# A change to a kernel

A Trainium2 kernel in raw Bass. Each change is traced through the code before it is run; then its result is given, and at the end why.

## The inputs

From the reference program:

~~~python
kernel_name = 'mk_audio_tower_d4_tok_aud1d512_r4_2a2860'
~~~

The reference program's inputs, by name, type and shape:

~~~text
x: float32 [64, 4000]
L0_attn_in_proj_w: float32 [3, 512, 128]
L0_attn_conv_w: float32 [3, 256, 4]
L0_attn_conv_b: float32 [3, 256]
L0_attn_x_proj_w: float32 [3, 64, 256]
L0_attn_dt_proj_w: float32 [3, 256, 32]
L0_attn_dt_proj_b: float32 [3, 256]
L0_attn_A_log: float32 [3, 256, 16]
L0_attn_D_param: float32 [3, 256]
L0_attn_out_proj_w: float32 [3, 128, 256]
L0_attn_ln_g: float32 [3, 128]
L0_attn_ln_b: float32 [3, 128]
L0_attn_lstm_w_ih: float32 [2, 256, 128]
L0_attn_lstm_w_hh: float32 [2, 256, 64]
L0_attn_lstm_b_ih: float32 [2, 256]
L0_attn_lstm_b_hh: float32 [2, 256]
L0_attn_fusion_w: float32 [128, 256]
L0_attn_fusion_b: float32 [128]
L0_ffn_switch_w: float32 [16, 128]
L0_ffn_switch_b: float32 [16]
L0_ffn_expert_w: float32 [16, 128, 128]
L0_ffn_expert_b: float32 [16, 128]
L1_attn_w_qkv: float32 [128, 384]
L1_attn_b_qkv: float32 [384]
L1_attn_w_proj: float32 [128, 128]
L1_attn_b_proj: float32 [128]
L1_ffn_ln1_g: float32 [128]
L1_ffn_ln1_b: float32 [128]
L1_ffn_Wr: float32 [128, 64]
L1_ffn_codebook: float32 [64, 64]
L1_ffn_W1: float32 [64, 128, 512]
L1_ffn_b1: float32 [64, 512]
L1_ffn_W2: float32 [64, 512, 128]
L1_ffn_b2: float32 [64, 128]
L1_ffn_Ws1: float32 [128, 256]
L1_ffn_bs1: float32 [256]
L1_ffn_Ws2: float32 [256, 128]
L1_ffn_bs2: float32 [128]
L1_ffn_ffln_g: float32 [128]
L1_ffn_ffln_b: float32 [128]
L1_ffn_Wf1: float32 [128, 512]
L1_ffn_bf1: float32 [512]
L1_ffn_Wf2: float32 [512, 128]
L1_ffn_bf2: float32 [128]
L2_attn_L_param: float32 [128, 64]
L2_attn_P_left: float32 [128, 64, 2]
L2_attn_P_right: float32 [128, 2, 64]
L2_attn_B: float32 [128, 64]
L2_attn_C: float32 [128, 64]
L2_attn_D: float32 [128]
L2_attn_log_dt: float32 [128, 1]
L2_ffn_Ws: float32 [128, 8]
L2_ffn_bs: float32 [8]
L2_ffn_W1: float32 [8, 128, 512]
L2_ffn_b1: float32 [8, 512]
L2_ffn_W2: float32 [8, 512, 128]
L2_ffn_b2: float32 [8, 128]
L3_attn_Wq: float32 [128, 128]
L3_attn_Wk: float32 [128, 128]
L3_attn_Wv: float32 [128, 128]
L3_ffn_router_w: float32 [128, 8]
L3_ffn_router_b: float32 [8]
L3_ffn_Wi: float32 [8, 128, 512]
L3_ffn_Wh: float32 [8, 128, 512]
L3_ffn_b: float32 [8, 512]
L3_ffn_Wo: float32 [8, 128, 128]
L3_ffn_bo: float32 [8, 128]
~~~

## The kernel

This version passes the check below. Parts that the changes do not touch are left out, as marked.

~~~python
import concourse.bass as bass
from concourse import mybir
from contextlib import ExitStack, contextmanager
import numpy as np
F32 = mybir.dt.float32
BF16 = mybir.dt.bfloat16
F16 = mybir.dt.float16
I32 = mybir.dt.int32
U32 = mybir.dt.uint32
ALU = mybir.AluOpType
ACT = mybir.ActivationFunctionType
AX = mybir.AxisListType
NB = 64
S = 33
# ... lines 15 to 24 left out
class Chain:
    def __init__(self, eng, sem):
        self.eng, self.sem, self.n, self.at = eng, sem, 0, None
    def __call__(self, ins):
        ins.then_inc(self.sem, 1)
        self.n += 1
        self.eng.wait_ge(self.sem, self.n if self.at is None else self.at + self.n)
# ... lines 32 to 38 left out
        self.at = None
        self.n = start + count * per
class Hold:
    def __init__(self, eng, passed):
        self.eng, self.passed = eng, passed
    def __call__(self, sem, value):
        self.eng.wait_ge(sem, value)
# ... lines 46 to 51 left out
def sbuf(nc, ctx, name, shape, dt=F32):
    return ctx.enter_context(nc.sbuf_tensor(unique(nc, name), shape, dt))
def psum(nc, ctx, name, shape, dt=F32):
# ... lines 55 to 59 left out
def stage(nc, names):
    Retired.entered += 1
    number = Retired.entered
    held = ExitStack()
    sems = [held.enter_context(nc.semaphore(unique(nc, n))) for n in names.split()]
    yield sems
    for s in sems:
        nc.gpsimd.sem_clear(s)
    for last, old in [r for r in Retired.waiting if r[0] < number]:
        old.close()
    Retired.waiting = [r for r in Retired.waiting if r[0] >= number] + [(Retired.entered, held)]
# ... lines 71 to 78 left out
LNU = [424, 424, 424, 420, 420]
# ... lines 80 to 85 left out
def layernorm(nc, cst, src, dst, gain=None, shift=None, fetch=()):
    with ExitStack() as ctx:
# ... lines 88 to 91 left out
        rstd = sbuf(nc, ctx, "rstd", [128, n, LNU[0]], F32)
        (centered, copied, squared_act, squared_dve, var_ready, logged, rstd_ready, scaled, shifted, fetched) = ctx.enter_context(
            stage(nc, "centered copied squared_act squared_dve var_ready logged rstd_ready scaled shifted fetched"))
# ... lines 95 to 112 left out
        def _(pe):
            def center(c):
                nc.tensor.matmul(cen(c), cst["cen"], part(src, c), start=True, stop=True).then_inc(centered, 1)
            def var(c):
# ... lines 117 to 123 left out
            var(0)
            center(3)
            var(1)
            center(4)
            for c in range(2, n):
                var(c)
# ... lines 130 to 132 left out
        def _(act):
            def square(c):
                act.wait_ge(centered, c + 1)
                nc.scalar.activation(squares(c), cen(c), ACT.Square).then_inc(squared_act, 1)
            def root(c):
                act.wait_ge(var_ready, c + 1)
                r = rstd[:, c, 0:LNU[c]]
                nc.scalar.activation(r, var_ps[:, c % 3, 0:LNU[c]], ACT.Ln, bias=cst["eps"]).then_inc(logged, 1)
                act.wait_ge(logged, c + 1)
                nc.scalar.activation(r, r, ACT.Exp, scale=-0.5).then_inc(rstd_ready, 1)
            nc.scalar.preload_act_table_set("natural_log_exp_and_others")
# ... lines 144 to 150 left out
        def _(dve):
# ... lines 152 to 156 left out
            def scale(c):
                dve.wait_ge(rstd_ready, c + 1)
                d, x, r = part(dst, c), cen(c), rstd[:, c, 0:LNU[c]]
                if gain is None:
# ... lines 161 to 169 left out
def layernorm_twice(nc, cst, src, once, twice, gain, shift, cols, fetch):
    with ExitStack() as ctx:
# ... lines 172 to 175 left out
        rstd = sbuf(nc, ctx, "rstd", [128, n, 2, LNU[0]], F32)
        eps2 = sbuf(nc, ctx, "eps2", [128, 1], F32)
        (cols_loaded, eps2_set, centered, copied, squared_act, squared_dve, var_ready, logged, logged_twice, rstd_ready, scaled,
         scaled_twice, shifted, fetched) = ctx.enter_context(
            stage(nc, "cols_loaded eps2_set centered copied squared_act squared_dve var_ready logged logged_twice rstd_ready scaled "
# ... lines 181 to 199 left out
        def _(pe):
            def center(c):
                nc.tensor.matmul(cen(c), cst["cen"], part(src, c), start=True, stop=True).then_inc(centered, 1)
            def var(c):
# ... lines 204 to 210 left out
            var(0)
            center(3)
            var(1)
            center(4)
            for c in range(2, n):
                var(c)
# ... lines 217 to 219 left out
        def _(act):
            def square(c):
                act.wait_ge(centered, c + 1)
                nc.scalar.activation(squares(c), cen(c), ACT.Square).then_inc(squared_act, 1)
            def root(c):
                act.wait_ge(var_ready, c + 1)
                v, r = var_ps[:, c % 3, 0:LNU[c]], rstd[:, c, :, 0:LNU[c]]
                nc.scalar.activation(r[:, 0, :], v, ACT.Ln, bias=cst["eps"]).then_inc(logged, 1)
                nc.scalar.activation(r[:, 1, :], v, ACT.Ln, scale=1.0 + EPS, bias=eps2[:, :]).then_inc(logged_twice, 1)
                act.wait_ge(logged, c + 1)
                act.wait_ge(logged_twice, c + 1)
                nc.scalar.activation(r, r, ACT.Exp, scale=-0.5).then_inc(rstd_ready, 1)
            nc.scalar.preload_act_table_set("natural_log_exp_and_others")
# ... lines 233 to 243 left out
        def _(dve):
# ... lines 245 to 249 left out
            def scale(c):
                dve.wait_ge(rstd_ready, c + 1)
                r = rstd[:, c, :, 0:LNU[c]]
# ... lines 253 to 262 left out
def tokenize(nc, cst, constants, mdct_dram, frames_dram, hT):
    with ExitStack() as ctx:
# ... lines 265 to 269 left out
        (mdct_loaded, const_loaded, framed, kept, blanked) = ctx.enter_context(stage(nc, "mdct_loaded const_loaded framed kept blanked"))
        loaded = ctx.enter_context(stage(nc, " ".join(f"loaded{c}" for c in range(NCH))))
# ... lines 272 to 314 left out
SQ = 13
SEQS = [13, 13, 13, 13, 12]
NSC = len(SEQS)
SCW = SQ * S
NI = NL * NSC
LAST = NI - NSC
# ... lines 321 to 327 stand in the diff
    l, c = j // NSC, j % NSC
    return l, c * SCW, SEQS[c] * S
def by_seq(ap):
    return ap.rearrange("p (b s) -> p b s", s=S)
def mamba_lstm(nc, cst, w_dram, cw_dram, lstm_dram, xn, m, hT, norm):
    with ExitStack() as ctx:
        def sb(name, shape, dt=F32):
            return sbuf(nc, ctx, name, shape, dt)
        w = sb("w", [128, NL, MWID])
        cw = sb("cw", [128, DCV, DIN])
        norm([(w[:, 0, :], w_dram[0]), (cw[:, :, :], cw_dram[0].unsqueeze(0).broadcast_to([128, DCV, DIN]))])
        wt = sb("wt", [128, 2, DCV, DIN])
        diag = sb("diag", [128, NL, 2, 128])
# ... lines 341 to 357 stand in the diff
        var = sb("var", [128, SCW])
        rstd = sb("rstd", [128, SCW])
        Bs = sb("Bs", [128, NBS, BG, SCW])
        Cs = sb("Cs", [128, NBS, BG, SCW])
        dBu = sb("dBu", [128, 2, 2 * SCW])
        hst = sb("hst", [128, HR, 2 * SCW])
# ... lines 364 to 374 left out
        bc_rows = nc.dram_tensor(unique(nc, "bc_rows"), [3, 2 * DST, SCW], F32, kind="Internal").ap()
        dA = psum(nc, ctx, "dA", [128, 2, 2 * BANK], F32)
        py = psum(nc, ctx, "py", [128, 2, BANK], F32)
        side = psum(nc, ctx, "side", [128, BANK], F32)
        gate_ps = psum(nc, ctx, "gate_ps", [128, BANK], F32)
        pre = gate_ps[:, 0:4 * NB].rearrange("p (g b) -> p g b", b=NB)
        act3 = gate_ps[:, 4 * NB:7 * NB].rearrange("p (g b) -> p g b", b=NB)
        (w_loaded, cw_loaded, l_loaded, l_zeroed, ones_set, edge_set, built_first, built, chain, x_ready, u_raw, z_ready, z_raw, u_gated,
# ... lines 383 to 390 stand in the diff
            stage(nc, "wop_ready wop_kept cent_ready cent_kept sq_ready var_ready var_kept var_logged rstd_ready m_scaled m_done"))
        (diag_ready, bias_set, lw_ready, gates_ready, half_set, tanhed, gated, prods_ready, c_ready, tc_ready, r_ready, hs_kept, fused, fused_added) = ctx.enter_context(
            stage(nc, "diag_ready bias_set lw_ready gates_ready half_set tanhed gated prods_ready c_ready tc_ready r_ready hs_kept fused fused_added"))
        b_loaded = ctx.enter_context(stage(nc, " ".join(f"b_loaded{k}" for k in range(NBS))))
        c_loaded = ctx.enter_context(stage(nc, " ".join(f"c_loaded{k}" for k in range(NBS))))
        block = ctx.enter_context(nc.Block())
        def W(l, name, a=0, n=None):
            at, width = MW[name]
            return w[:, l, at + a:at + (width if n is None else a + n)]
        def source(j):
            l, at, n = item(j)
# ... lines 402 to 404 left out
        def bank(j, what):
            if j == 0 and what in ("d0", "d1"):
                return py[:, int(what[1]), :]
            if j < 2 and what in ("x1", "z0"):
                return py[:, 0 if what == "x1" else 1, :]
            return gate_ps[:, :] if j < 2 and what == "z1" else side[:, :]
        @block.sync
        def _(sp):
# ... lines 413 to 419 left out
            def store(j):
                l, at, n = item(j)
                sp.wait_ge(xd_done, j + 1)
                sp.dma_start(bc_rows[j % 3, :, 0:n], xd[DTR:DTR + 2 * DST, j % 2, 0:n]).then_inc(rows_stored, 16)
            def rows(j, first, k):
                l, at, n = item(j)
# ... lines 426 to 435 left out
            for j in range(NI):
                l, at, n = item(j)
# ... lines 438 to 452 left out
        def _(pe):
            def mm(out, weight, moving, **kw):
                return nc.tensor.matmul(out, weight, moving, **kw)
            def project(j, k):
                l, at, n = item(j)
                if k == 3 or k == 5:
                    h = (k - 3) // 2
                    if h == 0:
# ... lines 461 to 464 left out
                        elif j >= 1:
# ... lines 466 to 470 left out
                        if j >= 2:
                            pe.wait_ge(d_read, 2 * j)
                    elif j == 1:
                        pe.wait_ge(d_read, 1)
                    elif j >= 2:
                        pe.wait_ge(u_raw, 2 * j - 3)
                    for r in range(DCV):
                        if j == 0 and h == 0:
                            pe.wait_ge(built_first, r + 1)
                        o = by_seq(bank(j, f"x{h}")[:, 0:n])[:, :, r:S]
# ... lines 481 to 483 left out
                if k == 7 or k == 8:
                    h = k - 7
                    if j == 1:
                        if h == 0:
                            pe.wait_ge(d_read, 2)
                        else:
                            pe.wait_ge(z_gated, 1)
                    elif j >= 2:
# ... lines 492 to 495 left out
                    mm(bank(j, f"z{h}")[:, 0:n], W(l, "wi", DIN + h * 128, 128), source(j), start=True,
# ... lines 497 to 504 left out
            def delta(j, h):
                l, at, n = item(j)
                if h == 0:
# ... lines 508 to 511 left out
                    if j >= 3:
                        pe.wait_ge(var_kept, j - 2)
                elif j == 0:
                    pe.wait_ge(z_gated, 1)
                else:
                    pe.wait_ge(d_read, 2 * j + 1)
                mm(bank(j, f"d{h}")[:, 0:n], W(l, "dw", h * 128, 128)[0:DTR + 2 * DST + 1, :], xd[:, j % 2, 0:n],
                   start=True, stop=True).then_inc(d_ready, 1)
            def back(j, k):
                l, at, n = item(j)
                if k == 12:
                    pe.wait_ge(xd_done, min(j + 4, NI))
                    pe.wait_ge(d_read, 2 * min(j + 3, NI))
                    if j >= 1:
                        pe.wait_ge(var_kept, j)
# ... lines 527 to 563 left out
            def fuse(c):
                l, at, n = item(LAST + c)
# ... lines 566 to 569 left out
                elif c >= 1:
# ... lines 571 to 575 left out
            def add(g):
                j, k = g // DST, g % DST
                l, at, n = item(j)
# ... lines 579 to 598 left out
            for g in range(NI * DST):
# ... lines 600 to 604 left out
                if (k == 6 or k == (2 if j else 3)) and j < LSTM_ITEMS:
# ... lines 606 to 610 left out
                elif j >= 1:
                    back(j - 1, k)
                elif k in (12, 15):
# ... lines 614 to 616 left out
                if k == 14 and j + 1 < LSTM_ITEMS:
# ... lines 618 to 624 left out
        def _(act):
            a = nc.scalar.activation
            link = Chain(act, chain)
            def opened(j):
                l, at, n = item(j)
                for h in range(2):
                    act.wait_ge(x_ready, 2 * j + h + 1)
                    last = a(u[:, j, h, 0:n], bank(j, f"x{h}")[:, 0:n], ACT.Silu, bias=W(l, "cb", h, 1))
                last.then_inc(u_gated, 1)
                for h in range(2):
                    act.wait_ge(z_ready, 2 * j + h + 1)
                    last = a(sz[:, j, h, 0:n], bank(j, f"z{h}")[:, 0:n], ACT.Silu)
                last.then_inc(z_gated, 1)
            def project(j, k):
                l, at, n = item(j)
                b = j % 2
                if k == 7 or k == 8:
                    h = k - 7
                    if h == 0 and j >= 2:
                        act.wait_ge(y_added, DST * (j - 2) + 1)
                        act.wait_ge(du_done, j - 1)
                    act.wait_ge(x_ready, 2 * j + h + 1)
                    a(u[:, b, h, 0:n], side[:, 0:n], ACT.Identity, bias=W(l, "cb", h, 1)).then_inc(u_raw, 1)
# ... lines 648 to 651 left out
                    a(sz[:, j % 3, 0, 0:n], side[:, 0:n], ACT.Copy).then_inc(z_raw, 1)
                if k == 11:
                    nc.scalar.preload_act_table_set("silu_and_others")
                    act.wait_ge(u_raw, 2 * j - 2)
                    a(u[:, b, :, 0:n], u[:, b, :, 0:n], ACT.Silu).then_inc(u_gated, 1)
                    act.wait_ge(z_raw, j - 1)
# ... lines 658 to 664 stand in the diff
                        act.wait_ge(rows_stored, 16 * (j - 1))
                        act.wait_ge(d_ready, 2 * (j - 1))
                    a(xd[0:64, b, 0:n], side[0:64, 0:n], ACT.Copy).then_inc(xd_done, 1)
            def delta(j, k):
                l, at, n = item(j)
                if k == 3 or k == 4:
                    h = k - 3
# ... lines 672 to 702 stand in the diff
                    act.wait_ge(cent_ready, j + 1)
                    if j >= 1:
                        act.wait_ge(var_ready, j)
                        act.wait_ge(m_scaled, j)
                    a(sq[:, 0:n], side[:, 0:n], ACT.Square).then_inc(sq_ready, 1)
                    a(cent[:, 0:n], side[:, 0:n], ACT.Copy).then_inc(cent_kept, 1)
                if k == 2:
                    act.wait_ge(var_ready, j + 1)
                    a(var[:, 0:n], side[:, 0:n], ACT.Copy).then_inc(var_kept, 1)
                if k == 8:
                    act.wait_ge(var_logged, j + 1)
                    a(rstd[:, 0:n], rstd[:, 0:n], ACT.Exp, scale=-0.5).then_inc(rstd_ready, 1)
                if k == 12:
                    act.wait_ge(m_scaled, j + 1)
                    a(m[:, at:at + n], m[:, at:at + n], ACT.Identity, bias=W(l, "b")).then_inc(m_done, 1)
# ... lines 718 to 723 left out
            def lstm_gates(t):
# ... lines 725 to 727 left out
                for g in range(3):
                    last = a(act3[:, g, :], pre[:, g, :], ACT.Tanh, scale=0.5, bias=lb[:, 2, g:g + 1])
                last.then_inc(tanhed, 1)
                a(gc[:, 0, :], pre[:, 3, :], ACT.Tanh, bias=lb[:, 0, 3:4])
                act.wait_ge(tanhed, t + 1)
                a(act3, act3, ACT.Identity, scale=0.5, bias=half[:, :]).then_inc(gated, 1)
# ... lines 734 to 742 left out
            def decay(g):
                j, k = g // DST, g % DST
                l, at, n = item(j)
                if k == 0:
                    act.wait_ge(dt_done, j + 1)
                if g >= 2:
                    act.wait_ge(h_ready, g - 1)
                for h in range(2):
                    o = by_seq(dA[:, g % 2, h * n:h * n + n])[:, :, 1:S]
                    last = a(o, by_seq(dt[:, j % 2, h, 0:n])[:, :, 1:S], ACT.Exp,
                             scale=negA[:, l, h * DST + k:h * DST + k + 1])
                last.then_inc(dA_ready, 1)
            def constants(l):
                link(a(negA[:, l, :], W(l, "alog"), ACT.Exp))
                link(a(negA[:, l, :], negA[:, l, :], ACT.Copy, scale=-1.0))
# ... lines 758 to 771 stand in the diff
            constants(0)
            act.wait_ge(dA_zeroed, 1)
            decay(0)
            decay(1)
            nc.scalar.preload_act_table_set("silu_and_others")
            opened(1)
            nc.scalar.preload_act_table_set("exp_and_others")
# ... lines 779 to 786 left out
            for g in range(NI * DST):
                j, k = g // DST, g % DST
                l, at, n = item(j)
# ... lines 790 to 792 left out
                if j < LSTM_ITEMS:
# ... lines 794 to 797 left out
                if j < LSTM_ITEMS:
                    if k in (2, 6, 10) and g != 2:
                        lstm_gates(t + (k - 2) // 4)
                    if k in (4, 8, 12):
                        lstm_keep(t + (k - 4) // 4)
                if j + 1 < NI and k in (3, 4, 5):
# ... lines 804 to 816 stand in the diff
                    if j == 0:
                        act.wait_ge(w_loaded, 16 * (NL - 1))
                    constants(j + 1)
                if j == 0 and k == 15:
                    keep_centered_weights(0)
                if j == 1 and k == 1:
                    keep_centered_weights(1)
# ... lines 824 to 830 stand in the diff
        def _(dve):
            v = nc.vector
            for r in reversed(range(DCV)):
                v.tensor_tensor(wt[:, 0, r, :], W(0, "wi", 0, DIN), cw[:, r, :], ALU.mult).then_inc(built_first, 1)
            v.memset(xd[DTR + 2 * DST:DTR + 2 * DST + 1, :, :], 1.0).then_inc(ones_set, 1)
            v.memset(dA[:, :, :], 0.0).then_inc(dA_zeroed, 1)
# ... lines 837 to 852 stand in the diff
                    dve.wait_ge(dBu_ready, DST * (j - 1))
                v.tensor_tensor(du[:, j % 2, :, 0:n], dt[:, j % 2, :, 0:n], u[:, j % 2, :, 0:n], ALU.mult).then_inc(du_done, 1)
            def gate(j):
                l, at, n = item(j)
                dve.wait_ge(y_added, DST * (j + 1))
# ... lines 858 to 861 left out
            def back(j):
                l, at, n = item(j)
                dve.wait_ge(rstd_ready, j + 1)
                dve.wait_ge(cent_kept, j + 1)
                v.scalar_tensor_tensor(out=m[:, at:at + n], in0=cent[:, 0:n], scalar=W(l, "g"), in1=rstd[:, 0:n],
                                       op0=ALU.mult, op1=ALU.mult).then_inc(m_scaled, 1)
# ... lines 868 to 881 left out
            def fuse(c):
                l, at, n = item(LAST + c)
# ... lines 884 to 886 left out
            def scan(g):
                j = g // DST
                l, at, n = item(j)
# ... lines 890 to 895 left out
            def weigh(g):
                j, k = g // DST, g % DST
                l, at, n = item(j)
# ... lines 899 to 905 left out
            for g in range(NI * DST):
# ... lines 907 to 910 left out
                if j < LSTM_ITEMS:
# ... lines 912 to 931 left out
        def _(pool):
            g_ = nc.gpsimd
            def build(l, r):
                if l >= 1:
                    pool.wait_ge(cw_loaded, 16 * l)
                    pool.wait_ge(w_loaded, 16 * (NL - 1))
# ... lines 938 to 945 stand in the diff
            pool.wait_ge(l_loaded, 112)
            g_.tensor_tensor(lb[:, 0, :], lb[:, 0, :], lb[:, 1, :], ALU.add).then_inc(bias_set, 1)
            for g in range(NI * DST):
                j, k = g // DST, g % DST
                l, at, n = item(j)
                q = g // BG
                if k == 0:
                    pool.wait_ge(du_done, j + 1)
                if k == 10:
                    if j + 1 < NI:
                        pool.wait_ge(du_done, j + 2)
                    if j >= 2:
                        pool.wait_ge(m_scaled, j - 1)
# ... lines 959 to 962 left out
                g_.tensor_tensor(dBu[:, g % 2, 0:2 * n].rearrange("p (a n) -> p a n", a=2), du[:, j % 2, :, 0:n],
# ... lines 964 to 966 left out
AT = 2 * S
# ... lines 968 to 974 left out
def channel_attention(nc, cst, a, x, hT, norm):
    with ExitStack() as ctx:
        def sb(name, shape, dt=F32):
            return sbuf(nc, ctx, name, shape, dt)
# ... lines 979 to 1000 left out
        (qk_made, v_made, qk_kept, v_kept, squared, summed, r_ready, normed, scored, exped, weighed, attended, out_kept, projected,
         added, dc, ac) = ctx.enter_context(
            stage(nc, "qk_made v_made qk_kept v_kept squared summed r_ready normed scored exped weighed attended out_kept projected "
# ... lines 1004 to 1058 left out
        def _(act):
            link = Chain(act, ac)
            def exp(u):
# ... lines 1062 to 1064 left out
                nc.scalar.activation(sc[:, u % 2, :, :].rearrange("p s n -> p (s n)"), ps[:, u % 2, :], ACT.Exp).then_inc(exped, 1)
            def square(u):
# ... lines 1067 to 1069 left out
                nc.scalar.activation(sq[:, :, :, :], qk[:, u % 2, :, :, :], ACT.Square).then_inc(squared, 1)
            def keep_v(u):
# ... lines 1072 to 1074 left out
                nc.scalar.activation(vT[:, u % 4, :], pv[:, 0:UW], ACT.Identity, bias=cols[:, 0:1]).then_inc(v_kept, 1)
# ... lines 1076 to 1080 left out
            def root(u):
                act.wait_ge(summed, u + 1)
                link(nc.scalar.activation(r[:, u % 2, :], r[:, u % 2, :], ACT.Ln))
                nc.scalar.activation(r[:, u % 2, :], r[:, u % 2, :], ACT.Exp, scale=-0.5).then_inc(r_ready, 1)
            nc.scalar.preload_act_table_set("natural_log_exp_and_others")
# ... lines 1086 to 1156 left out
def frame_attention(nc, cst, a, x, hT, norm):
    with ExitStack() as ctx:
        def sb(name, shape, dt=F32):
            return sbuf(nc, ctx, name, shape, dt)
# ... lines 1161 to 1177 left out
        (q_made, k_made, v_made, q_kept, k_kept, v_kept, scored, read, centered, exped, p_ready, turned, pT_ready, out_ready, out_added,
         dc) = ctx.enter_context(
            stage(nc, "q_made k_made v_made q_kept k_kept v_kept scored read centered exped p_ready turned pT_ready out_ready out_added "
# ... lines 1181 to 1240 left out
        def _(act):
            def keep(u):
                for to, p, made, kept in ((qT, pq, q_made, q_kept), (kT, pk, k_made, k_kept)):
# ... lines 1244 to 1246 left out
                    nc.scalar.activation(to[:, u % 2, :], p[:, 0:UW], ACT.Copy, scale=D ** -0.5 if to is qT else 1.0).then_inc(kept, 1)
# ... lines 1248 to 1251 left out
            def exp(u):
                act.wait_ge(centered, u + 1)
                for j in range(GB):
                    last = nc.scalar.activation(sc[:, u % 2, j, :], sc[:, u % 2, j, :], ACT.Exp, bias=mx[:, u % 2, j:j + 1],
# ... lines 1256 to 1262 left out
            nc.scalar.preload_act_table_set("natural_log_exp_and_others")
# ... lines 1264 to 1306 left out
        def sb(name, shape, dt=F32):
            return sbuf(nc, ctx, name, shape, dt)
# ... lines 1309 to 1315 left out
class PrepareTaps:
    def __init__(self, nc, ctx, taps, a):
        def sb(name, shape, dt=F32):
            return sbuf(nc, ctx, name, shape, dt)
# ... lines 1320 to 1327 left out
        self.loaded, self.exped, self.dc = ctx.enter_context(stage(nc, "loaded exped dve_chain"))
# ... lines 1329 to 1334 left out
    def act(self, act, j):
        if j == 0:
# ... lines 1337 to 1339 left out
            self.nc.scalar.activation(self.dt[:, :], log_dt, ACT.Exp)
            self.nc.scalar.activation(L, L, ACT.Exp).then_inc(self.exped, 1)
# ... lines 1342 to 1395 left out
class RecurTaps:
    def __init__(self, nc, ctx, taps):
        self.nc, self.taps = nc, taps
        (self.dc,) = ctx.enter_context(stage(nc, "taps_chain"))
# ... lines 1400 to 1426 left out
def state_space(nc, cst, taps, x, hT):
    with ExitStack() as ctx:
        diag = sbuf(nc, ctx, "diag", [128, PE_TAPS, 128])
        y = sbuf(nc, ctx, "y", [128, NT])
        py = psum(nc, ctx, "py", [128, 8, BANK])
        (diag_ready, summed, dc) = ctx.enter_context(stage(nc, "diag_ready summed dve_chain"))
# ... lines 1433 to 1463 left out
class Expert:
    def __init__(self, nc, ctx, a, key, E, K, bias):
# ... lines 1466 to 1471 left out
        if bias:
# ... lines 1473 to 1477 left out
def first_of_largest(v, link, iota, low, src, cand, mx, first, oh, full):
# ... lines 1479 to 1486 left out
    link(v.tensor_tensor(oh, low[:, 0:E].unsqueeze(1).broadcast_to(full), over(first), ALU.is_equal))
def moe(nc, cst, a, key, x, out, pre, F, act_fn, prob, capacity=None, code=None, shared=None, beside=None, late=False):
# ... lines 1489 to 1497 left out
    iota, iota16, low, index, tri, trash = (cst[n] for n in ("iota", "iota16", "low", "index", "tri", "trash"))
# ... lines 1499 to 1503 left out
    with ExitStack() as ctx:
        def sb(name, shape, dt=F32):
            return sbuf(nc, ctx, name, shape, dt)
# ... lines 1507 to 1516 left out
        w_loaded = ctx.enter_context(stage(nc, " ".join(f"w_loaded{j}" for j in range(UN))))
# ... lines 1518 to 1520 left out
        with ExitStack() as c1:
# ... lines 1522 to 1548 left out
            if code is not None:
                wr, cb, DR = code
                r = s1("r", [DR, NT])
            if shared is not None:
# ... lines 1553 to 1556 left out
            (r_ready, r_kept, rows_turned, rows_kept, rows_stored, logits_ready, up, h_ready, down, base_kept, b2_ready) = c1.enter_context(
                stage(nc, "r_ready r_kept rows_turned rows_kept rows_stored logits_ready up h_ready down base_kept b2_ready"))
            (dc, exp_ready, exped, combined, counted, e_ready, e_turned, eid_ready, r_marked, t_marked, p_marked, b_marked,
             inverted) = c1.enter_context(
                stage(nc, "dve_chain exp_ready exped combined counted e_ready e_turned eid_ready r_marked t_marked p_marked b_marked inverted"))
# ... lines 1562 to 1569 left out
            def _(sp):
                for g, (t0, t1) in enumerate(groups):
# ... lines 1572 to 1578 left out
            def _(pe):
# ... lines 1580 to 1585 left out
                def logits(t):
                    lhs, rhs = (x, pre.w[:, :]) if code is None else (r, cb[:, :])
                    return nc.tensor.matmul(L[0:TT, t // per, t % per * E:(t % per + 1) * E], tile(lhs)[:, t, :], rhs,
                                            start=True, stop=True, skip_group_check=True)
                for g in range(NG):
                    if code is not None:
# ... lines 1592 to 1594 left out
                if code is not None:
# ... lines 1596 to 1601 left out
                if shared is not None:
# ... lines 1603 to 1622 left out
                if shared is not None:
# ... lines 1624 to 1628 left out
                pe.wait_ge(e_ready, 1)
# ... lines 1630 to 1639 left out
            def _(act):
# ... lines 1641 to 1645 left out
                if beside is not None:
                    beside.load(act)
                if shared is not None:
                    nc.scalar.activation(b2s[:, :], cb2, ACT.Copy, scale=SHARED_SCALE).then_inc(b2_ready, 1)
                for g in range(NG):
                    if code is not None:
# ... lines 1652 to 1655 left out
                if shared is not None:
                    nc.scalar.preload_act_table_set("silu_and_others")
                    act.wait_ge(b2_ready, 1)
                    def keep_base(c):
                        act.wait_ge(down, c + 1)
                        nc.scalar.activation(base[:, c * SHW:(c + 1) * SHW], P[:, c % 2, 0:SHW], ACT.Identity, scale=SHARED_SCALE,
                                             bias=b2s[:, :]).then_inc(base_kept, 1)
                    for c in range(NSH):
# ... lines 1664 to 1666 left out
                        for f in range(FS):
                            last = nc.scalar.activation(hid[:, c % 2, f, :], Q[:, c % 3, f * SHW:(f + 1) * SHW], ACT.Silu, bias=cb1[:, f:f + 1])
# ... lines 1669 to 1672 left out
                    nc.scalar.preload_act_table_set("natural_log_exp_and_others")
                act.wait_ge(exp_ready, 1)
                t = cand[:, :, :] if prob else gate[1][:, :]
                nc.scalar.activation(t, t, ACT.Exp).then_inc(exped, 1)
# ... lines 1677 to 1681 left out
            def _(dve):
# ... lines 1683 to 1688 left out
                if code is None:
# ... lines 1690 to 1692 left out
                first_of_largest(v, link, iota, low, l[:, :, :], cand[:, :, :], mx[:, 0, :], first[:, :], oh[0][:, :, :], full)
                by_e = "p e t -> p t e"
                if K == 2:
                    link(v.scalar_tensor_tensor(out=left[:, :, :], in0=oh[0][:, :, :], scalar=-1e30, in1=l[:, :, :],
                                                op0=ALU.mult, op1=ALU.add))
                    first_of_largest(v, link, iota, low, left[:, :, :], cand[:, :, :], mx[:, 1, :], first[:, :], oh[1][:, :, :], full)
# ... lines 1699 to 1714 left out
                if capacity is None:
# ... lines 1716 to 1730 left out
                if capacity is not None:
# ... lines 1732 to 1738 left out
                v.tensor_scalar(ef[:, :], ef[:, :], float(E - 1), None, ALU.min).then_inc(e_ready, 1)
                if capacity is not None:
# ... lines 1741 to 1763 left out
                share = [gate[0][:, :] if capacity is None else keepg[:, 0, :], gate[1][:, :] if K == 2 else None]
# ... lines 1765 to 1785 left out
        with ExitStack() as c1:
# ... lines 1787 to 1796 left out
            if beside is not None:
                beside.place(c1)
            (turned, xT_ready, up, h_ready, down, y_ready, shares_turned, shares_kept) = c1.enter_context(
                stage(nc, "turned xT_ready up h_ready down y_ready shares_turned shares_kept"))
            (weighed, added_up, dc) = c1.enter_context(stage(nc, "weighed added_up dve_chain"))
            loaded = [s.sem for s in cst["y_back"]] if late else c1.enter_context(stage(nc, " ".join(f"loaded{g}" for g in range(NG))))
# ... lines 1803 to 1812 left out
            def _(sp):
# ... lines 1814 to 1816 left out
                if not late:
                    for j in range(NTILE - UN, NTILE):
                        sp.wait_ge(*through(given, j))
                    for g, (t0, t1) in enumerate(groups):
# ... lines 1821 to 1824 left out
            def _(pool):
# ... lines 1826 to 1836 left out
                if late:
                    for j in range(NTILE - UN, NTILE):
                        pool.wait_ge(*through(given, j))
                    for g, (t0, t1) in enumerate(groups):
# ... lines 1841 to 1844 left out
            def _(pe):
# ... lines 1846 to 1884 left out
                for j in range(NTILE + back):
# ... lines 1886 to 1893 left out
                    if beside is not None and j < NTILE:
# ... lines 1895 to 1965 left out
            def _(act):
                def hidden(j):
# ... lines 1968 to 1970 left out
                    for f in range(FC):
                        last = nc.scalar.activation(eh[:, j % 3, f, :], ph[:, j % 2, f * ST:(f + 1) * ST], act_fn,
                                                    bias=wb[:, j % UN, W1 + W2 + f:W1 + W2 + f + 1])
# ... lines 1974 to 1988 left out
def moe_pair(nc, cst, a, key, x, out, pre, F, act_fn, code, shared, beside):
# ... lines 1990 to 1998 left out
    iota, iota16, low, index, tri, trash = (cst[n] for n in ("iota", "iota16", "low", "index", "tri", "trash"))
# ... lines 2000 to 2002 left out
    with ExitStack() as ctx:
        def sb(name, shape, dt=F32):
            return sbuf(nc, ctx, name, shape, dt)
# ... lines 2006 to 2018 left out
        with ExitStack() as c1:
# ... lines 2020 to 2086 left out
            def _(pe):
# ... lines 2088 to 2173 left out
                pe.wait_ge(e_ready, 1)
# ... lines 2175 to 2186 left out
            def _(act):
# ... lines 2188 to 2203 left out
                def keep_base(c):
                    act.wait_ge(down, c + 1)
                    nc.scalar.activation(base[:, c * SHW:(c + 1) * SHW], P[:, c % 2, 0:SHW], ACT.Identity, scale=SHARED_SCALE,
                                         bias=b2s[:, :]).then_inc(base_kept, 1)
# ... lines 2208 to 2225 left out
            def _(dve):
# ... lines 2227 to 2256 left out
                v.tensor_scalar(ef[:, :], ef[:, :], float(E - 1), None, ALU.min).then_inc(e_ready, 1)
# ... lines 2258 to 2294 left out
        with ExitStack() as c1:
# ... lines 2296 to 2473 left out
            def _(act):
                def hidden(j):
# ... lines 2476 to 2478 left out
                    for f in range(FC):
                        last = nc.scalar.activation(eh[:, j % 3, f, :], ph[:, j % 2, f * ST:(f + 1) * ST], act_fn,
                                                    bias=wb[:, j % UN, W1 + W2 + f:W1 + W2 + f + 1])
# ... lines 2482 to 2499 left out
def switch_dense(nc, cst, a, x, hT, wr, rb, keep_t, b2, we, sel, beside):
# ... lines 2501 to 2504 left out
    iota, low, tri = (cst[n] for n in ("iota", "low", "tri"))
    with ExitStack() as ctx:
        def sb(name, shape, dt=F32):
            return sbuf(nc, ctx, name, shape, dt)
# ... lines 2509 to 2546 left out
        before, each = (turned[0:TT, b, 0:NTT * E] for b in range(2))
# ... lines 2548 to 2622 left out
        def _(act):
# ... lines 2624 to 2630 left out
            nc.scalar.activation(cand[:, :, :], cand[:, :, :], ACT.Exp).then_inc(exped, 1)
# ... lines 2632 to 2659 left out
        def _(dve):
# ... lines 2661 to 2687 left out
            v.tensor_tensor(oh[:, :, :], low[:, 0:E].unsqueeze(1).broadcast_to(full), over(first[:, :]), ALU.is_equal).then_inc(oh_ready, 1)
# ... lines 2689 to 2734 left out
def two_layer_parts(nc, ctx, x, w1, b1, w2, b2, out, F, terms):
# ... lines 2736 to 2740 left out
    def attach(block):
# ... lines 2742 to 2773 left out
        def _(dve):
            for t in terms:
                nc.vector.tensor_tensor(out[:, :], out[:, :], t[:, :], ALU.add).then_inc(summed, 1)
                dve.wait_ge(summed, 1 if t is terms[0] else 2)
# ... lines 2778 to 2813 left out
PERB = 6
# ... lines 2815 to 2819 left out
def lstm_experts(nc, cst, a, weights, x, hT, norm):
    with ExitStack() as ctx:
        def sb(name, shape, dt=F32):
            return sbuf(nc, ctx, name, shape, dt)
# ... lines 2824 to 2828 left out
        wi, wh, scale = weights
        xs = sb("xs", [128, 2, TS, BP], F16)
        with ExitStack() as c1:
            w = sbuf(nc, c1, "w", [128, LE])
            rb = sbuf(nc, c1, "rb", [AT, LE])
            bias = sbuf(nc, c1, "b", [128, 6 * PERB])
# ... lines 2835 to 2849 left out
        py = psum(nc, ctx, "py", [128, BANK])
# ... lines 2851 to 2853 left out
        seeded, gates_ready, activated, c_ready, tc_ready, h_ready, high_ready, parts_ready, hw_ready = [s16[2 * i:2 * i + 2] for i in range(9)]
# ... lines 2855 to 2859 left out
        def col(z, e):
            bank, c = pair(z, e)
# ... lines 2862 to 2878 left out
        def _(pe):
# ... lines 2880 to 2885 left out
            def product(q, t, u, z_, e, wp, rhs):
                bank, c = col(z_, e)
                return nc.tensor.matmul(pg[q][:, bank, c:c + CB], (wh if u else wi)[:, wp, q * HE + e, GO[z_] * D:(GO[z_] + 1) * D], rhs,
                                        start=False, stop=False, skip_group_check=True)
            def gates(q, t):
# ... lines 2891 to 2897 left out
                if t >= 1:
                    pe.wait_ge(high_ready[q], t)
# ... lines 2900 to 2927 left out
        def _(act):
# ... lines 2929 to 2935 left out
            for t in range(TS):
                for q in range(2):
# ... lines 2938 to 2950 left out
                    elif t + q >= 1:
                        act.wait_ge(high_ready[1 - q], t + q)
                    a(tc[:, 0:HC], z[:, q, 4, :], ACT.Tanh).then_inc(tc_ready[q], 1)
        @block.vector
        def _(dve):
# ... lines 2956 to 2972 left out
            for t in range(TS):
                for q in range(2):
# ... lines 2975 to 2986 left out
                    if t + 1 < TS:
                        v.tensor_tensor(hs[:, q, 0, :], z[:, q, 2, :], tc[:, 0:HC], ALU.mult).then_inc(high_ready[q], 1)
                        dve.wait_ge(high_ready[q], t + 1)
# ... lines 2990 to 3010 left out
        self.nc, self.cst = nc, cst
        self.w, self.scale = (wi, wh), scale
# ... lines 3013 to 3054 left out
        link, v, mx, row, k, kf, scale = self.link, self.nc.vector, self.mx, self.row, self.k, self.kf, self.scale
# ... lines 3056 to 3106 left out
def prepare_experts(nc, cst, tables, x, w, rb, wT, xs, bias, bz, scale, bo, hT):
# ... lines 3108 to 3111 left out
    with ExitStack() as ctx:
        def sb(name, shape, dt=F32):
            return sbuf(nc, ctx, name, shape, dt)
# ... lines 3115 to 3129 left out
        iota, low = cst["iota"][0:AT, :], cst["low"][0:AT, :]
# ... lines 3131 to 3148 left out
        def _(act):
# ... lines 3150 to 3153 left out
            nc.scalar.activation(gate[1][:, :], gate[1][:, :], ACT.Exp).then_inc(exped, 1)
# ... lines 3155 to 3209 left out
        at = i % HH // HD * HD
# ... lines 3211 to 3237 left out
        cst[n] = t[:, :]
    def norm(fetch=()):
        layernorm(nc, cst, hT, xn, fetch=fetch)
# ... lines 3241 to 3255 left out
def lay_out_rest(I, f):
# ... lines 3257 to 3286 left out
    for q in range(2):
        for z in range(4):
            for e in range(HE):
                bank, c = pair(z, e)
# ... lines 3291 to 3316 left out
        cst, constants = {}, []
# ... lines 3318 to 3341 left out
        at, width = MW[name]
# ... lines 3343 to 3377 left out
~~~

## The check

Each version is built for the chip and then run in the instruction-level simulator with its race detector on. The run must end, and the outputs must be finite and agree with the reference within bounds. A version can fail by a data race, a semaphore race, a deadlock, NaN or inf, wrong values, a read of memory that it has not written, or a refusal by the build. The simulator fills memory that was never written with NaN and refuses most reads of bytes that still belong to an earlier tile.

## Change 1, to the kernel above

~~~diff
--- before.py
+++ after.py
@@ -321,7 +321,9 @@
 BG, NBS = 2, 4
 NGR = DST // BG
 HR = 5
-SER_A, SER_B, SER_C = 0.5673937377696069, -0.44049436669574327, 0.8059644831764592
+KAPPA = 2.0 ** -20
+BELOW_ONE = 1.0 - 2.0 ** -22
+LOG_KAPPA = -20 * 0.6931471805599453
 PER_ITEM = 3
 LSTM_ITEMS = S // PER_ITEM
 def item(j):
@@ -341,17 +343,16 @@
         wop = sb("wop", [128, NL, 2, 128])
         cen = sb("cen", [128, 128])
         negA = sb("negA", [128, NL, 2 * DST])
-        edge = sb("edge", [128, 2])
+        edge = sb("edge", [128, 4])
         u = sb("u", [128, 2, 2, SCW])
         sz = sb("sz", [128, 3, 2, SCW])
         dt = sb("dt", [128, 2, 2, SCW])
         du = sb("du", [128, 2, 2, SCW])
         xd = sb("xd", [DTR + 2 * DST + 1, 2, SCW])
+        mag = sb("mag", [128, 2, SCW])
         e = sb("e", [128, 2, SCW])
-        ser = sb("ser", [128, 2, SCW])
-        ln = sb("ln", [128, 2, SCW])
+        low = sb("low", [128, 2, SCW])
         pos = sb("pos", [128, 2, SCW])
-        small = sb("small", [128, 2, SCW], mybir.dt.int8)
         yz = sb("yz", [128, 2, SCW])
         cent = sb("cent", [128, SCW])
         sq = sb("sq", [128, SCW])
@@ -383,8 +384,8 @@
          z_gated, xd_ready, xd_done, rows_stored) = ctx.enter_context(
             stage(nc, "w_loaded cw_loaded l_loaded l_zeroed ones_set edge_set built_first built act_chain x_ready u_raw z_ready z_raw u_gated "
                       "z_gated xd_ready xd_done rows_stored"))
-        (d_ready, e_abs, d_read, e_ready, ser_ready, ln_ready, marked, ser_done, patched, dt_done, du_done) = ctx.enter_context(
-            stage(nc, "d_ready e_abs d_read e_ready ser_ready ln_ready marked ser_done patched dt_done du_done"))
+        (d_ready, mag_ready, d_read, e_ready, w_ready, sq_w_ready, ln_ready, low_logged, low_ready, high_ready, dt_done, du_done) = ctx.enter_context(
+            stage(nc, "d_ready mag_ready d_read e_ready w_ready sq_w_ready ln_ready low_logged low_ready high_ready dt_done du_done"))
         (dA_zeroed, dBu_ready, dA_ready, h_ready, weighed, y_added, y_gated) = ctx.enter_context(
             stage(nc, "dA_zeroed dBu_ready dA_ready h_ready weighed y_added y_gated"))
         (wop_ready, wop_kept, cent_ready, cent_kept, sq_ready, var_ready, var_kept, var_logged, rstd_ready, m_scaled, m_done) = ctx.enter_context(
@@ -658,7 +659,7 @@
                     a(sz[:, j % 3, 0, 0:n], sz[:, j % 3, 0, 0:n], ACT.Silu)
                     act.wait_ge(z_ready, 2 * j + 2)
                     a(sz[:, j % 3, 1, 0:n], side[:, 0:n], ACT.Silu).then_inc(z_gated, 1)
-                    nc.scalar.preload_act_table_set("exp_and_others")
+                    nc.scalar.preload_act_table_set("exp_and_others" if j - 2 < LSTM_ITEMS - 1 else "natural_log_exp_and_others")
                 if k == 14:
                     act.wait_ge(xd_ready, j + 1)
                     if j >= 2:
@@ -672,31 +673,31 @@
                     act.wait_ge(d_ready, 2 * j + h + 1)
                     if j >= 1:
                         act.wait_ge(dt_done, j)
-                    a(e[:, h, 0:n], bank(j, f"d{h}")[:, 0:n], ACT.Abs).then_inc(e_abs, 1)
+                    a(mag[:, h, 0:n], bank(j, f"d{h}")[:, 0:n], ACT.Abs).then_inc(mag_ready, 1)
                     a(pos[:, h, 0:n], bank(j, f"d{h}")[:, 0:n], ACT.Relu).then_inc(d_read, 1)
                 if k == 4:
-                    act.wait_ge(e_abs, 2 * j + 2)
-                    a(e[:, :, 0:n], e[:, :, 0:n], ACT.Exp, scale=-1.0).then_inc(e_ready, 1)
+                    act.wait_ge(mag_ready, 2 * j + 2)
+                    a(e[:, :, 0:n], mag[:, :, 0:n], ACT.Exp, scale=-1.0).then_inc(e_ready, 1)
                 if k == 5:
+                    a(low[:, :, 0:n], mag[:, :, 0:n], ACT.Exp).then_inc(w_ready, 1)
+                    act.wait_ge(w_ready, j + 1)
+                    a(low[:, :, 0:n], low[:, :, 0:n], ACT.Square, scale=KAPPA, bias=edge[:, 1:2]).then_inc(sq_w_ready, 1)
+            def steps(j, k):
+                l, at, n = item(j)
+                if k == 7:
+                    act.wait_ge(sq_w_ready, j + 1)
+                    a(low[:, :, 0:n], low[:, :, 0:n], ACT.Ln, bias=edge[:, 2:3]).then_inc(low_logged, 1)
                     act.wait_ge(e_ready, j + 1)
-                    a(ser[:, :, 0:n], e[:, :, 0:n], ACT.Square, scale=SER_A, bias=edge[:, 0:1]).then_inc(ser_ready, 1)
-                    a(small[:, :, 0:n], e[:, :, 0:n], ACT.Relu, scale=-4000.0, bias=edge[:, 1:2]).then_inc(marked, 1)
-            def logs(j, d):
-                if d is None or d < NI - 2:
-                    nc.scalar.preload_act_table_set("natural_log")
-                elif d == NI - 2:
-                    nc.scalar.preload_act_table_set("natural_log_exp_and_others")
-                if j is not None:
-                    l, at, n = item(j)
-                    a(ln[:, :, 0:n], e[:, :, 0:n], ACT.Ln, bias=1.0).then_inc(ln_ready, 1)
-                if d is not None:
-                    l, at, n = item(d)
-                    act.wait_ge(var_kept, d + 1)
-                    if d >= 1:
-                        act.wait_ge(m_scaled, d)
-                    a(rstd[:, 0:n], var[:, 0:n], ACT.Ln, bias=cst["eps"]).then_inc(var_logged, 1)
-                if d is None or d < NI - 2:
-                    nc.scalar.preload_act_table_set("exp_and_others")
+                    a(e[:, :, 0:n], e[:, :, 0:n], ACT.Ln, bias=edge[:, 0:1]).then_inc(ln_ready, 1)
+                if k == 8:
+                    act.wait_ge(low_logged, j + 1)
+                    a(low[:, :, 0:n], low[:, :, 0:n], ACT.Exp, scale=-0.5, bias=edge[:, 3:4]).then_inc(low_ready, 1)
+            def logs(d):
+                l, at, n = item(d)
+                act.wait_ge(var_kept, d + 1)
+                if d >= 1:
+                    act.wait_ge(m_scaled, d)
+                a(rstd[:, 0:n], var[:, 0:n], ACT.Ln, bias=cst["eps"]).then_inc(var_logged, 1)
             def back(j, k):
                 l, at, n = item(j)
                 if k == 0:
@@ -758,14 +759,14 @@
                 for h in range(2):
                     a(diag[:, l, h, :], cst["ident"], ACT.Copy, scale=W(l, "dp", h, 1)).then_inc(diag_ready, 1)
             nc.scalar.preload_act_table_set("silu_and_others")
-            act.wait_ge(edge_set, 1)
+            act.wait_ge(edge_set, 4)
             opened(0)
             nc.scalar.preload_act_table_set("natural_log_exp_and_others")
             project(0, 14)
             for k in (3, 4, 5):
                 delta(0, k)
-            l, at, n = item(0)
-            a(ln[:, :, 0:n], e[:, :, 0:n], ACT.Ln, bias=1.0).then_inc(ln_ready, 1)
+            for k in (7, 8):
+                steps(0, k)
             act.wait_ge(l_loaded, 112)
             act.wait_ge(bias_set, 1)
             a(lb[:, 2, :], lb[:, 0, :], ACT.Copy, scale=0.5).then_inc(lw_ready, 1)
@@ -804,13 +805,19 @@
                     delta(j + 1, k)
                 if j + 2 < NI:
                     project(j + 2, k)
-                if k == 7 and (j + 1 < NI or j >= 2):
-                    logs(j + 1 if j + 1 < NI else None, j - 2 if j >= 2 else None)
+                if k == 7 and j < LSTM_ITEMS:
+                    nc.scalar.preload_act_table_set("natural_log_exp_and_others")
+                if k in (7, 8) and j + 1 < NI:
+                    steps(j + 1, k)
+                if k == 7 and j >= 2:
+                    logs(j - 2)
+                if k == 9 and j < LSTM_ITEMS:
+                    nc.scalar.preload_act_table_set("exp_and_others")
                 if j == NI - 1 and k == 10:
                     back(NI - 2, 0)
                 if j == NI - 1 and k == 13:
                     back(NI - 2, 2)
-                    logs(None, NI - 2)
+                    logs(NI - 2)
                 if j == NI - 1 and k == 14:
                     back(NI - 2, 8)
                 if j < NL - 1 and k == 9:
@@ -824,7 +831,7 @@
             back(NI - 2, 12)
             for k in (0, 2):
                 back(NI - 1, k)
-            logs(None, NI - 1)
+            logs(NI - 1)
             for k in (8, 12):
                 back(NI - 1, k)
         @block.vector
@@ -837,16 +844,12 @@
             v.memset(gc[:, 1, :], 0.0)
             def soften(j):
                 l, at, n = item(j)
-                dve.wait_ge(ser_ready, j + 1)
-                t = ser[:, :, 0:n]
-                v.scalar_tensor_tensor(out=t, in0=t, scalar=SER_C, in1=e[:, :, 0:n], op0=ALU.add, op1=ALU.mult).then_inc(ser_done, 1)
                 dve.wait_ge(ln_ready, j + 1)
-                dve.wait_ge(marked, j + 1)
-                dve.wait_ge(ser_done, j + 1)
-                v.copy_predicated(ln[:, :, 0:n], small[:, :, 0:n], t).then_inc(patched, 1)
-                dve.wait_ge(patched, j + 1)
                 dve.wait_ge(d_read, 2 * j + 2)
-                v.tensor_tensor(dt[:, j % 2, :, 0:n], pos[:, :, 0:n], ln[:, :, 0:n], ALU.add).then_inc(dt_done, 1)
+                v.tensor_tensor(e[:, :, 0:n], pos[:, :, 0:n], e[:, :, 0:n], ALU.add).then_inc(high_ready, 1)
+                dve.wait_ge(low_ready, j + 1)
+                dve.wait_ge(high_ready, j + 1)
+                v.tensor_tensor(dt[:, j % 2, :, 0:n], e[:, :, 0:n], low[:, :, 0:n], ALU.max).then_inc(dt_done, 1)
                 dve.wait_ge(dt_done, j + 1)
                 dve.wait_ge(u_gated, j + 1)
                 if j >= 2:
@@ -938,8 +941,8 @@
                 if l >= 2:
                     pool.wait_ge(x_ready, 2 * NSC * (l - 1))
                 g_.tensor_tensor(wt[:, l % 2, r, :], W(l, "wi", 0, DIN), cw[:, r, :], ALU.mult).then_inc(built, 1)
-            g_.memset(edge[:, 0:1], SER_B)
-            g_.memset(edge[:, 1:2], 4000.0 / 32).then_inc(edge_set, 1)
+            for at, value in enumerate((BELOW_ONE, KAPPA / 2, -KAPPA * KAPPA / 6, LOG_KAPPA)):
+                g_.memset(edge[:, at:at + 1], value).then_inc(edge_set, 1)
             g_.memset(half[:, :], 0.5).then_inc(half_set, 1)
             g_.memset(whh[:, :, :, :], 0.0).then_inc(l_zeroed, 1)
             g_.tensor_tensor(cen[:, :], cst["ident"], cst["avg"], ALU.subtract)
~~~

### Trace

1. The hunks, in order.
 - Constants: SER_A, SER_B and SER_C leave; KAPPA = 2^-20, BELOW_ONE = 1 - 2^-22 and LOG_KAPPA arrive.
 - Buffers: `edge` goes from 2 to 4 columns; `mag` and `low` replace `ser` and `ln`; int8 `small` goes.
 - Semaphores: e_abs, ser_ready, marked, ser_done and patched leave; mag_ready, w_ready, sq_w_ready, low_logged, low_ready and high_ready arrive.
 - ACT `project` k == 11: the table set after Silu depends on j.
 - ACT `delta` k 3 to 5, new `steps` k 7 and 8, and a shorter `logs(d)`.
 - ACT prologue: `edge_set` wait 4, and `steps(0, 7)`, `steps(0, 8)`.
 - ACT loop: preloads at k 7 and 9, steps at 7 and 8, logs at 7; the tail calls take one argument.
 - DVE `soften`: an add and a max replace the patching.
 - Pool: four memsets of `edge`.

2. Is the space larger? SCW = 13*33 = 429. `ser` and `ln` were 2*429*4 = 3432 bytes each per partition, and `mag` and `low` are the same size. `small` frees 858 bytes and `edge` costs 8 more. The total shrinks. Semaphores in that stage call go from 11 to 12, one more; the Trainium skill gives 256 per core, and the full live count cannot be formed from the printed lines.

3. Is `edge` written before use? The Pool loop writes columns 0, 1, 2 and 3, each with `.then_inc(edge_set, 1)`. ACT has `act.wait_ge(edge_set, 4)` before `opened(0)`, ahead of all delta and steps calls. All four increments are needed to meet 4, so every column has landed. The loop variable `at` is reassigned later by `l, at, n = item(j)`, so nothing stale survives.

4. The arithmetic: does it still give softplus? With w = exp(|x|), low = K / sqrt((Kw + K/2)^2 - K^2/6) = 1/sqrt((w + 1/2)^2 - 1/6).
 - The series of ln(1 + 1/w) about w + 1/2 is 1/s + 1/(12 s^3), which this form matches. At w = 1: 1/sqrt(2.0833) = 0.6928 against 0.6931, slightly below.
 - High branch: pos + ln(e + BELOW_ONE). At e = 1e-6 the sum is low by 2.4e-7, above the fp32 rounding there, so the max takes low, which is accurate when w is large. At e = 1 the error of the high branch is about 1e-7.
 - For x > 0, pos is added before the max, and low never exceeds 0.693, below the true value, so high wins.

 The values hold on both sides.

5. Can Ln meet zero or a negative argument, or something overflow? The smallest argument is K^2 * 2.083, about 1.9e-12, and positive. The scaled square overflows only past |x| of about 58, and w itself past 88. Nothing printed suggests deltas of that size, though the input distribution is not printed. In the high branch e + BELOW_ONE is at least BELOW_ONE. The multiplied exponent is about 27/2 plus LOG_KAPPA = -13.86, and rounding there costs about 1e-6 relative. No NaN source is seen.

6. ACT read-after-write inside one item, for j = 0.
 - k = 3 and 4 write mag[:,0] and mag[:,1], taking mag_ready to 2; k = 4 waits 2 and writes e, with e_ready 1.
 - k = 5 reads mag (already waited for), writes low, w_ready 1, waits 1, squares in place, sq_w_ready 1.
 - steps 7 waits sq_w_ready 1, logs low, low_logged 1; waits e_ready 1, logs e in place, ln_ready 1.
 - steps 8 waits low_logged 1, writes low, low_ready 1.

 For j = 7 the values are mag_ready 16 and 8 elsewhere. The last item, NI-1, gets NI of each. Every in-place step is covered by a semaphore.

7. DVE: `soften(j)` waits ln_ready j+1 and d_read 2j+2, so e and pos (both halves) have landed. It writes e, raises high_ready, then waits low_ready j+1 and high_ready j+1 before `ALU.max`. The operands are fp32 in SBUF and start at partition 0, so no quadrant difference arises.

8. Write-after-read across items: could ACT overwrite e, pos or low while DVE reads them? `delta` k = 3 has `act.wait_ge(dt_done, j)` for j >= 1, before Abs. dt_done is raised by the max, the last reader of e and low, and the add reading pos precedes it through high_ready. The e write at k = 4 and the low write at k = 5 follow on ACT's queue. mag's old reader, the w Exp, was waited for through w_ready in the same item. That closes the reuse.

9. dt slot j % 2: it was read by the decays of item j-2 on ACT. Those were issued before `steps(j, 7)`, and DVE waits for ln_ready from that step as earlier; ACT is strict FIFO per the Trainium skill. low_ready comes later still, so the ordering is no weaker.

10. Table sets. LSTM_ITEMS = 33 // 3 = 11.
 - Items 0 to 10: k = 7 loads the log+exp set, steps and logs run, k = 9 returns to the exp set. k = 11 then ends on the exp set while j-2 < 10, else on the log+exp set.
 - From item 11 on, k = 7 finds the log+exp set left by item 10's or later k = 11; no preload is needed.
 - Between 7 and 9, `lstm_keep` runs at k = 8, and at item 10 also at k = 12, under the log+exp set. Its body is left out; a tanh there may not be in that set. The Trainium skill says a missing function is normally prevented, since the back end puts a load before an activation that needs one. That costs time, not correctness.

11. rstd: `logs(j - 2)` at k = 7 keeps var_kept and m_scaled waits. Before, it ran for j >= 2 as well, with the tail calls for NI-2 and NI-1. var_logged still reaches NI, so `back(d, 8)` is served.

12. Does the later low_ready make a cycle? DVE's soften(j+1) formerly needed ACT up to k = 7; now it needs ACT at k = 8. If DVE calls soften ahead of the scan that ACT needs to reach k = 8 (decay waits `h_ready, g - 1`), both stop. The DVE loop body and the decay call's place are left out. Pool waits du_done j+2 at k = 10, so soften lies before the scan of k = 10; slots 8 or 9 may suit. In the prologue steps(0, 7) and (0, 8) run together without needing soften. The question stays open on unseen lines.

13. Stale names: no printed line still uses ser, small, marked or the two-argument logs. All waits on removed semaphores went with them.

14. Weighing: no fault is shown by printed lines. The riskiest new access is DVE's in-place write of `e`, closed by `act.wait_ge(dt_done, j)` against the next item. The remaining doubt is the unseen place of soften (deadlock), then table contents. The forecast is a pass.

Verdict before the run: it passes the check (chance of passing: 77 in 100).

### Result

The version produced NaN or inf.

~~~text
NonfiniteError: dt.float32@mag_291_set:[[858, 128], [1, 858]]_acted has 6458 nonfinite elements, 5.880317599067599%
~~~

## Trying a fix

The message counts 6458 nonfinite values among 128 * 858 = 109824, 5.88 percent, in something `_acted` from `mag`. It names no instruction. `mag` is read by two Exps: the one with `scale=-1.0` can only underflow, while `a(low[:, :, 0:n], mag[:, :, 0:n], ACT.Exp)`, new in the change, gives inf once |x| passes about 88. So some deltas do pass 88; step 5 named that bound and doubted such inputs. Between 58 and 88 the scaled Square would overflow next. A repair that keeps this Exp has to bound the exponent before w is formed. Bounding w afterwards leaves the inf, and a minimum on DVE would make ACT wait for left-out DVE order. On ACT, r = Relu(32 - |x|) and then Exp(32 - r) give exp(min(|x|, 32)), and both use one bias column.

~~~diff
--- before.py
+++ after.py
@@ -324,4 +324,5 @@
 KAPPA = 2.0 ** -20
 BELOW_ONE = 1.0 - 2.0 ** -22
+MAG_CAP = 32.0
 LOG_KAPPA = -20 * 0.6931471805599453
 PER_ITEM = 3
@@ -344,5 +345,5 @@
         cen = sb("cen", [128, 128])
         negA = sb("negA", [128, NL, 2 * DST])
-        edge = sb("edge", [128, 4])
+        edge = sb("edge", [128, 5])
         u = sb("u", [128, 2, 2, SCW])
         sz = sb("sz", [128, 3, 2, SCW])
@@ -680,6 +681,8 @@
                     a(e[:, :, 0:n], mag[:, :, 0:n], ACT.Exp, scale=-1.0).then_inc(e_ready, 1)
                 if k == 5:
-                    a(low[:, :, 0:n], mag[:, :, 0:n], ACT.Exp).then_inc(w_ready, 1)
-                    act.wait_ge(w_ready, j + 1)
+                    a(low[:, :, 0:n], mag[:, :, 0:n], ACT.Relu, scale=-1.0, bias=edge[:, 4:5]).then_inc(w_ready, 1)
+                    act.wait_ge(w_ready, 2 * j + 1)
+                    a(low[:, :, 0:n], low[:, :, 0:n], ACT.Exp, scale=-1.0, bias=edge[:, 4:5]).then_inc(w_ready, 1)
+                    act.wait_ge(w_ready, 2 * j + 2)
                     a(low[:, :, 0:n], low[:, :, 0:n], ACT.Square, scale=KAPPA, bias=edge[:, 1:2]).then_inc(sq_w_ready, 1)
             def steps(j, k):
@@ -760,5 +763,5 @@
                     a(diag[:, l, h, :], cst["ident"], ACT.Copy, scale=W(l, "dp", h, 1)).then_inc(diag_ready, 1)
             nc.scalar.preload_act_table_set("silu_and_others")
-            act.wait_ge(edge_set, 4)
+            act.wait_ge(edge_set, 5)
             opened(0)
             nc.scalar.preload_act_table_set("natural_log_exp_and_others")
@@ -942,5 +945,5 @@
                     pool.wait_ge(x_ready, 2 * NSC * (l - 1))
                 g_.tensor_tensor(wt[:, l % 2, r, :], W(l, "wi", 0, DIN), cw[:, r, :], ALU.mult).then_inc(built, 1)
-            for at, value in enumerate((BELOW_ONE, KAPPA / 2, -KAPPA * KAPPA / 6, LOG_KAPPA)):
+            for at, value in enumerate((BELOW_ONE, KAPPA / 2, -KAPPA * KAPPA / 6, LOG_KAPPA, MAG_CAP)):
                 g_.memset(edge[:, at:at + 1], value).then_inc(edge_set, 1)
             g_.memset(half[:, :], 0.5).then_inc(half_set, 1)
~~~

With the exponent at most 32, w stays below 8e13 and the scaled square below 6e15, so Exp, Square and Ln stay finite. For x below -32 the result is about 1.3e-14 instead of something smaller, and rounding in 32 - |x| costs about 1e-6 relative in `low`. `w_ready` now rises twice per item, `edge_set` reaches 5, and space grows by 4 bytes. The unseen place of `soften` and the table contents at `lstm_keep` remain the risks. A pass is likelier than not. Chance of passing: 84 in 100.

The patched version passed the check.

The run confirms that bounding the exponent removes the nonfinite values, and that no second failure of the check was hidden behind them; the patched version was not run on a chip. The patch cures the fault. It gives up `low` below x = -32, held near 1.3e-14, and adds one ACT activation with a wait per item. The printed code shows no second uncapped positive Exp of a delta.

## Why change 1 failed

The deciding rule is fp32 range: arithmetic on the code, with the check refusing nonfinite values. The kernel before the change took only `exp(-|x|)` of a delta, which lies between 0 and 1 whatever the projection gives, so it needed no bound.

Chip harm is unclear. If the first Exp and the Square give +Inf past their range, Ln maps +Inf to +Inf, and the Exp after it gives 0 for -Inf as the Trainium skill's ScalarE page states for exp, `low` becomes 0. `ALU.max` then picks the right branch for positive x. For large negative x it picks that 0 over the slightly negative high branch, within about 1e-25 of the true value. What the chip's Exp and Square give past their range, and what Ln gives for +Inf, is not settled by the runs.

The trace in hindsight. Step 5 met the fault and let it go: it worked out both overflow bounds, then set them aside with "Nothing printed suggests deltas of that size". That assumed a bound no line supplies. The printed code shows `Abs` of a matmul result feeding a positive `Exp` with no minimum between, where the replaced lines used only a negative exponent; that contrast marked the risk before the run.

Step 4 shared the gap: it checked the formula for moderate w and said high wins for positive x, without asking whether low stays finite there. Step 14 then named the reuse of `e` as the riskiest access and left the range out of the weighing.

A smaller slip: step 6 gives the last item "NI of each", but `mag_ready` reaches twice NI. Step 12 left a possible deadlock open. The patch does not touch the place of `soften`, and the patched version ran to its end, so that deadlock is not there.

To carry over. When a rewrite takes an exponential that can grow, such as exp(|x|) in place of exp(-|x|), look for a cap in the code or a known bound on the inputs that keeps the exponential and every square after it inside fp32. An overflow threshold with neither is an open risk that belongs in the weighing.
